# A change to a kernel

A Trainium2 kernel in raw Bass. Each change is traced through the code before it is run; then its result is given, and at the end why.

## The inputs

The reference program's inputs, by name, type and shape:

~~~text
L0_attn_hidden_states: float32 [4, 2048, 256]
L0_attn_in_proj_w: float32 [1024, 256]
L0_attn_conv_w: float32 [512, 4]
L0_attn_conv_b: float32 [512]
L0_attn_x_proj_w: float32 [96, 512]
L0_attn_dt_proj_w: float32 [512, 64]
L0_attn_dt_proj_b: float32 [512]
L0_attn_A_log: float32 [512, 16]
L0_attn_D_param: float32 [512]
L0_attn_out_proj_w: float32 [256, 512]
L0_ffn_wqkv: float32 [2, 256, 1536]
L0_ffn_q_scale: float32 [2, 64]
L0_ffn_k_scale: float32 [2, 64]
L0_ffn_wo: float32 [2, 512, 256]
L0_ffn_ln_g: float32 [2, 256]
L0_ffn_ln_b: float32 [2, 256]
L0_ffn_w1: float32 [2, 256, 1364]
L0_ffn_b1: float32 [2, 1364]
L0_ffn_w2: float32 [2, 682, 256]
L0_ffn_b2: float32 [2, 256]
L1_attn_Wq: float32 [256, 256]
L1_attn_bq: float32 [256]
L1_attn_Wk: float32 [256, 256]
L1_attn_bk: float32 [256]
L1_attn_Wv: float32 [256, 256]
L1_attn_bv: float32 [256]
L1_attn_gamma: float32 [256]
L1_attn_beta: float32 [256]
L1_ffn_gate_w: float32 [64, 256]
L1_ffn_gate_b: float32 [64]
L1_ffn_w1: float32 [64, 176, 256]
L1_ffn_w2: float32 [64, 256, 176]
L1_ffn_w3: float32 [64, 176, 256]
L1_ffn_ws1: float32 [352, 256]
L1_ffn_ws2: float32 [256, 352]
L1_ffn_ws3: float32 [352, 256]
~~~

## The kernel

This version passes the check below. Parts that the changes do not touch are left out, as marked.

~~~python
from contextlib import ExitStack
import numpy as np
import concourse.bass as bass
from concourse import mybir
from concourse.alu_op_type import AluOpType as ALU
F32 = mybir.dt.float32
BF16 = mybir.dt.bfloat16
I32 = mybir.dt.int32
ACT = mybir.ActivationFunctionType
AX = mybir.AxisListType
P = 128
B, L, D = 4, 2048, 256
T = B * L
NT = T // P
WPB = L // P
CH = 512
CT = CH // P
NC = T // CH
DH = D // P
NL = 2
H, DK = 8, 64
HK = DK // 2
INNER = H * DK
HID = int(D * 4 * 2 / 3)
# ... lines 25 to 30 left out
SLOTS = 70
NS = 5
DI, NST, WC, R = 512, 16, 4, 64
Q = DI // P
CPB = L // CH
RING = 4
NE, CAP = 64, 128
EXT = D + NE + 1
HA, DA = 16, 16
# ... lines 40 to 45 left out
KB = 0.21
BJ = -(-HID // NJ)
# ... lines 48 to 51 left out
    return c * CT + c // (WPB // CT) + 2
def tiles(ap):
    return ap.rearrange("(j p) d -> p j d", p=P)
def program(nc, A, out, book):
    xs = nc.dram_tensor("stream", [NS * SLOTS * P, D], F32).ap()
    ssm_out = nc.dram_tensor("ssm_out", [CH + T, D], F32).ap()
# ... lines 58 to 63 stand in the diff
    out_rows = out.rearrange("b t d -> (b t) d")
    def rows(stage, slot, n, shift=0):
        at = (stage * SLOTS + slot) * P + shift
        return xs[at:at + n, :]
    with ExitStack() as top:
        def const(name, shape, dt=F32):
            return top.enter_context(nc.sbuf_tensor(name, shape, dt))
        ident = const("ident", [P, P])
        identb = const("identb", [P, P], BF16)
        mhalf = const("mhalf", [P, 2 * H])
        zrow = const("zrow", [P, D])
        with nc.cleanup_on_exit(), ExitStack() as ctx:
            setup(nc, ctx, ident, identb, mhalf, zrow)
        with nc.cleanup_on_exit(), ExitStack() as ctx:
            mamba(nc, ctx, A, rows, x_in, ssm_out, ident, mhalf, zrow)
        for l in range(NL):
            with nc.cleanup_on_exit(), ExitStack() as ctx:
                attention(nc, ctx, A, rows, l, ident, identb, mhalf, xb_d)
# ... lines 82 to 92 stand in the diff
    def ps(name, cols):
        return ctx.enter_context(nc.psum_tensor(name + tag, [P, cols], F32))
    def sem(name):
        return nc.alloc_semaphore(name + tag)
    return sb, ps, sem
def setup(nc, ctx, ident, identb, mhalf, zrow):
    sb, ps, sem = allocators(nc, ctx)
    s_id0, s_id1 = sem("id0"), sem("id1")
    with nc.Block() as block:
        @block.gpsimd
        def _(pool):
            pool.memset(ident[:], 0.0)
            pool.memset(identb[:], 0.0).then_inc(s_id0, 1)
            pool.wait_ge(s_id0, 1)
            for m in (ident, identb):
                pool.affine_select(out=m[:], in_=m[:], compare_op=ALU.not_equal, fill=1.0, base=0,
                                   pattern=[[-1, P]], channel_multiplier=1).then_inc(s_id1, 1)
            pool.memset(zrow[:], 0.0)
            pool.memset(mhalf[:], -0.5)
def mamba(nc, ctx, A, rows, x_in, ssm_out, ident, mhalf, zrow):
    sb, ps, sem = allocators(nc, ctx)
    NG, BANKS, STEPS = 4, 4, Q * 4
    TILES = STEPS * 4
# ... lines 116 to 131 left out
    xT = sb("mxT", [P, DH, CH])
# ... lines 133 to 136 left out
    sz = [sb(f"sz{k}", [P, Q, CH]) for k in range(2)]
# ... lines 138 to 146 left out
    s_win, s_cw, s_w, s_x, s_sxn, s_st, s_bw, s_zeros = (
# ... lines 148 to 153 left out
    s_tr, s_inx, s_inz, s_xp, s_dt, s_ac, s_op = (sem("m_" + n) for n in ("tr", "inx", "inz", "xp", "dt", "ac", "op"))
    s_xT, s_xr, s_zr, s_u, s_sz, s_xd, s_rl, s_ea, s_ln, s_hl, s_ex, s_so = (
# ... lines 156 to 158 left out
    def kept(i):
        b, at = i // (CPB * TILES), i % (CPB * TILES)
# ... lines 161 to 165 left out
    with nc.Block() as block:
        @block.tensor
        def _(pe):
# ... lines 169 to 289 left out
        def _(act):
# ... lines 291 to 384 left out
            def save_last(i):
                if i % 4 == 0:
                    act.wait_ge(s_sc, i + 1)
                    src = hs[i // 4 % 2][:, CH - 1:CH]
                else:
                    act.wait_ge(s_hc, weighed(i))
                    src = p_h[:, (i % BANKS + 1) * CH - 1:(i % BANKS + 1) * CH]
# ... lines 392 to 468 left out
            def gate(c, q):
                dve.wait_ge(s_sz, c + 1)
                dve.wait_ge(s_ac, (c * Q + q + 1) * NG)
                dve.tensor_tensor(out=sz[c % 2][:, q], in0=p_acc[:], in1=sz[c % 2][:, q], op=ALU.mult).then_inc(s_yz, 1)
# ... lines 473 to 646 left out
def attention(nc, ctx, A, rows, l, ident, identb, mhalf, xb_d):
    sb, ps, sem = allocators(nc, ctx, f"_{l}")
# ... lines 649 to 651 left out
    base, tab = ([sb(f"{n}{k}", [P, 4, DK]) for k in range(2)] for n in ("base", "tab"))
# ... lines 653 to 669 left out
    p_qk, p_v, p_s, p_t, p_o = (ps(n, w) for n, w in (
        ("p_qk", 2 * INNER), ("p_v", INNER), ("p_s", 2 * INNER), ("p_t", 2 * INNER), ("p_o", INNER)))
# ... lines 672 to 674 left out
    s_w, s_none, s_zeros, s_zeroed = (sem(n) for n in ("a_weights", "a_none", "a_zeros", "a_zeroed"))
    s_hx, s_base, s_res, s_out = ([sem(f"a_{n}{k}") for k in range(2)] for n in ("hx", "base", "res", "out"))
# ... lines 677 to 681 left out
    s_rs, s_n2, s_n2c, s_rden, s_o, s_xo = (sem("a_" + n) for n in ("rs", "n2", "n2c", "rden", "o", "xo"))
    s_rn, s_rot, s_qsc, s_kn = (sem("a_" + n) for n in ("rn", "rot", "qsc", "kn"))
# ... lines 684 to 690 left out
    with nc.Block() as block:
# ... lines 692 to 873 left out
        def _(dve):
# ... lines 875 to 911 left out
            def rotate(f):
                k = f % 2
                tk = tab[k][:].rearrange("p (a s) c -> p a s c", a=2)
                def per_head(x, n):
                    return x.unsqueeze(2).to_broadcast([P, 2, H, n])
                dve.wait_ge(s_tab, f + 1)
                if f > 0:
                    dve.wait_ge(s_qkT, f)
                dve.wait_ge(s_sq, f + 1)
                dve.tensor_tensor(out=rc4, in0=qk4, in1=per_head(tk[:, :, 0, :], DK), op=ALU.mult)
                if f > 0:
                    dve.wait_ge(s_rot, f)
                dve.tensor_tensor(out=rs4[:, :, :, 0:HK], in0=qk4[:, :, :, HK:DK], in1=per_head(tk[:, :, 1, 0:HK], HK),
                                  op=ALU.mult)
                dve.tensor_tensor(out=rs4[:, :, :, HK:DK], in0=qk4[:, :, :, 0:HK], in1=per_head(tk[:, :, 1, HK:DK], HK),
                                  op=ALU.mult).then_inc(s_rs, 1)
                if f > 1:
                    dve.wait_ge(s_rn, f - 1)
                dve.tensor_reduce(n2[k][:], sq[:].rearrange("p (h c) -> p h c", c=DK), AX.X, ALU.add).then_inc(s_n2, 1)
                dve.wait_ge(s_n2, f + 1)
                dve.tensor_scalar(n2[k][:], n2[k][:], 1e-24, None, ALU.max).then_inc(s_n2c, 1)
# ... lines 933 to 951 left out
        def _(pool):
# ... lines 953 to 980 left out
        def _(sp):
# ... lines 982 to 1017 left out
def gated(nc, ctx, A, rows, l, ident, mhalf):
    sb, ps, sem = allocators(nc, ctx, f"_{l}")
# ... lines 1020 to 1027 left out
    st, mv, rstd = sb("gst", [P, CT, 6]), sb("gmv", [P, CT, 2]), sb("grstd", [P, CT])
    gg = [sb(f"gg{k}", [BJ, CH]) for k in range(2)]
    hid = sb("ghid", [BJ, NJ, CH])
    p_tr = ps("p_tr", DH * CH)
    p_a, p_g = ([ps(f"{n}{k}", CH) for k in range(2)] for n in ("p_a", "p_g"))
    p_y = ps("p_y", CT * D)
    s_w = sem("g_weights")
    s_h, s_r, s_out = ([sem(f"g_{n}{k}") for k in range(2)] for n in ("h", "r", "out"))
    s_tr, s_w1, s_w2, s_gelu = (sem("g_" + n) for n in ("tr", "w1", "w2", "gelu"))
    s_st, s_mv, s_var, s_rs, s_norm, s_hT, s_hid, s_y, s_rb = (
        sem("g_" + n) for n in ("st", "mv", "var", "rs", "norm", "hT", "hid", "y", "rb"))
    with nc.Block() as block:
        @block.sync
        def _(sp):
# ... lines 1042 to 1049 left out
            for j in range(NJ):
                n = BLK[j]
                sp.dma_start(w2[0:n, j, :], A["L0_ffn_w2"][l, j * BJ:j * BJ + n, :]).then_inc(s_w, 16)
                for q in range(2):
                    at = q * HID + j * BJ
# ... lines 1055 to 1073 left out
        def _(pe):
# ... lines 1075 to 1114 left out
        def _(act):
            act.wait_ge(s_w, 16 * GLOADS)
            for c in range(NC):
                for j in range(NJ):
                    n, k = BLK[j], j % 2
                    if NJ * c + j > 1:
                        act.wait_ge(s_hid, NJ * c + j - 1)
                    act.wait_ge(s_w1, NJ * c + j + 1)
                    act.activation(gg[k][0:n, :], p_g[k][0:n, :], ACT.Gelu, bias=b1[0:n, 1, j:j + 1]).then_inc(s_gelu, 1)
        @block.vector
        def _(dve):
# ... lines 1126 to 1151 left out
            def gate(c, j):
                n, k = BLK[j], j % 2
                if j == 0 and c > 0:
                    dve.wait_ge(s_w2, 2 * c)
                dve.wait_ge(s_gelu, NJ * c + j + 1)
                dve.scalar_tensor_tensor(out=hid[0:n, j], in0=p_a[k][0:n, :], scalar=b1[0:n, 0, j:j + 1],
                                         in1=gg[k][0:n, :], op0=ALU.add, op1=ALU.mult).then_inc(s_hid, 1)
            def residual(c, half):
# ... lines 1160 to 1163 left out
                dve.tensor_tensor(out=rr, in0=p_y[:, 2 * half * D:(2 * half + 2) * D], in1=rr,
                                  op=ALU.add).then_inc(s_y, 1)
# ... lines 1166 to 1168 left out
            for c in range(NC):
# ... lines 1170 to 1173 left out
                for j in range(3, NJ):
                    gate(c, j)
# ... lines 1176 to 1179 left out
        @block.gpsimd
        def _(pool):
            def rsqrt(c):
                pool.wait_ge(s_var, c + 1)
                pool.tensor_tensor(out=rstd[:], in0=rstd[:], in1=mhalf[:, 0:CT], op=ALU.pow).then_inc(s_rs, 1)
            pool.wait_ge(s_w, 16 * GLOADS)
            rsqrt(0)
            for c in range(NC):
                if c + 1 < NC:
                    rsqrt(c + 1)
                pool.wait_ge(s_r[c % 2], 16 * (c // 2 + 1))
# ... lines 1191 to 1197 stand in the diff
    st, mv, rs = sb("rst", [P, CT, 6]), sb("rmv", [P, CT, 2]), sb("rrs", [P, CT])
    xe = [sb(f"xe{k}", [P, CT, EXT]) for k in range(NX3)]
    xT = sb("rxT", [P, DH, CH])
    w_kv = sb("w_kv", [P, DH, 2 * D])
    b_kv = sb("b_kv", [P, 2 * D])
    ones = sb("ones", [P, P])
    ks = sb("rks", [P, CT, 2 * D])
    kr, kt = (sb(n, [P, CT, D]) for n in ("kr", "kt"))
    cs = sb("rcs", [P, CPB, CT, 2, D])
# ... lines 1207 to 1209 left out
    gb = sb("gb", [P, NE])
# ... lines 1211 to 1229 left out
    p_tr = ps("rp_tr", DH * CH)
    p_k = [ps(f"rp_k{k}", 2 * D) for k in range(2)]
    p_kv, p_l = ps("rp_kv", 512), ps("rp_l", 512)
    p_ks = p_kv[:, D:2 * D]
    p_h = [ps(f"rp_h{k}", CH) for k in range(2)]
# ... lines 1235 to 1241 stand in the diff
        sem("r_" + n) for n in ("tr", "kp", "kvsum", "lg", "pos", "sp", "z"))
    s_sf, s_xT, s_kg, s_lex, s_sg, s_zs = (sem("r_" + n) for n in ("sf", "xT", "kg", "lex", "sg", "zs"))
    s_sm, s_x1, s_st, s_mv, s_va, s_ln, s_ka, s_krs, s_kr, s_kvst, s_lmx, s_lsub = (
        sem("r_" + n) for n in ("sm", "mixed", "st", "mv", "va", "ln", "ka", "krs", "kr", "kvst", "lmx", "lsub"))
    s_lsum, s_lrec, s_sc, s_sb, s_m8, s_m6, s_mr, s_mkf, s_mb, s_ms, s_ma = (
        sem("r_" + n) for n in ("lsum", "lrec", "sc", "sb", "m8", "m6", "mr", "mkf", "mb", "ms", "ma"))
    s_sl, s_sw, s_s8, s_so, s_idx, s_tk, s_tw, s_sh = (
        sem("r_" + n) for n in ("sl", "sw", "s8", "so", "idx", "tk", "tw", "sh"))
    s_rs, s_onesb, s_tri, s_iota, s_tok = (sem("r_" + n) for n in ("rs", "onesb", "tri", "iota", "tok"))
    def each(t):
        return t[:].unsqueeze(2).to_broadcast([P, CT, NE])
    with nc.Block() as block:
        @block.sync
        def _(sp):
            def load_mix(f):
                k = f % 2
                if f > 1:
                    sp.wait_ge(s_sx1[k], 16 * (f // 2))
                    sp.wait_ge(s_ln, f - 1)
                sp.dma_start(f0[k][:], tiles(rows(4, chunk_slot(f), CH))).then_inc(s_x[k], 16)
                sp.dma_start(s0[k][:], tiles(ssm_out[(f + 1) * CH:(f + 2) * CH, :])).then_inc(s_x[k], 16)
                sp.dma_start(x[k][:], tiles(x_in[f * CH:(f + 1) * CH, :])).then_inc(s_x[k], 16)
            def store_sum(f):
                sp.wait_ge(s_x1, f + 1)
                sp.dma_start(tiles(x1_d[f * CH:(f + 1) * CH, :]), x[f % 2][:]).then_inc(s_sx1[f % 2], 16)
            def store_norm(f):
                sp.wait_ge(s_ln, f + 1)
                sp.dma_start(tiles(xn1_d[f * CH:(f + 1) * CH, :]),
                             xe[f % NX3][:, :, 0:D]).then_inc(s_sxn[f % NX3], 16)
            def store_kv(b):
                sp.wait_ge(s_kvst, b + 1)
                sp.dma_start(kv_d[b * P:(b + 1) * P, :], kvs[:]).then_inc(s_kvo, 16)
            load_mix(0)
            sp.dma_start(w_g[:], A["L1_ffn_gate_w"].rearrange("(c p) n -> p c n", p=P)).then_inc(s_w, 16)
            sp.dma_start(gb[:], A["L1_ffn_gate_b"].unsqueeze(0).to_broadcast([P, NE])).then_inc(s_w, 16)
            for q, a in enumerate(("L1_ffn_ws1", "L1_ffn_ws3")):
                sp.dma_start(ws13[:, :, q, :], A[a].rearrange("(c p) n -> p c n", p=P)).then_inc(s_w, 16)
            for o, a, b in ((0, "L1_attn_Wk", "L1_attn_bk"), (D, "L1_attn_Wv", "L1_attn_bv")):
                sp.dma_start(w_kv[:, :, o:o + D], A[a].rearrange("(c p) n -> p c n", p=P)).then_inc(s_w, 16)
                sp.dma_start(b_kv[:, o:o + D], A[b].unsqueeze(0).to_broadcast([P, D])).then_inc(s_w, 16)
# ... lines 1282 to 1284 left out
            sp.dma_start(kvm[:], A["c_blocks"]).then_inc(s_w, 16)
            sp.dma_start(y_d[0:1, :], zrow[0:1, :]).then_inc(s_y0, 16)
            for u in range(CPB):
                sp.dma_start(cs[:, u], A["c_rope"][u * CH:(u + 1) * CH, :].rearrange(
                    "(j p) (a d) -> p j a d", p=P, a=2)).then_inc(s_cs, 16)
            store_sum(0)
# ... lines 1291 to 1296 stand in the diff
                    store_norm(c + 1)
                if c % CPB == 0 and c > 0:
                    store_kv(c // CPB - 1)
                if c + 2 < NC:
                    store_sum(c + 2)
                sp.wait_ge(s_zs, c + 1)
                sp.dma_start(tiles(y_d[c * CH + 1:(c + 1) * CH + 1, :]), zs[:]).then_inc(s_sz, 16)
            store_kv(B - 1)
            sp.wait_ge(s_y0, 16)
            for k in range(2):
# ... lines 1307 to 1312 stand in the diff
        def _(pe):
            def turn(f):
                if f > 1:
                    pe.wait_ge(s_zs, f - 1)
                pe.wait_ge(s_ln, f + 1)
                for h in range(DH):
                    for j in range(CT):
                        ins = pe.transpose(p_tr[:, h * CH + j * P:h * CH + (j + 1) * P],
                                           xe[f % NX3][:, j, h * P:(h + 1) * P], ident[:])
                ins.then_inc(s_tr, 1)
            def gate_scores(c):
                if c > 0:
                    pe.wait_ge(s_lsub, c)
                pe.wait_ge(s_xT, c + 1)
                for j in range(CT):
                    for f in range(DH):
                        ins = pe.matmul(p_l[:, j * NE:(j + 1) * NE], xT[:, f, j * P:(j + 1) * P], w_g[:, f, :],
# ... lines 1330 to 1372 left out
            def shared_out(c):
# ... lines 1374 to 1380 left out
                ins.then_inc(s_z, 1)
# ... lines 1382 to 1400 left out
        @block.scalar
        def _(act):
            def front(f):
                act.wait_ge(s_x[f % 2], 48 * (f // 2 + 1))
                act.activation(f0[f % 2][:], f0[f % 2][:], ACT.Silu).then_inc(s_sf, 1)
            def turn(f):
                if f > 0:
# ... lines 1408 to 1413 stand in the diff
                act.wait_ge(s_ka, 4 * c + 4)
                act.activation(kg, kg, ACT.Gelu).then_inc(s_kg, 1)
            def gate_scores(c):
                if c > 0:
                    act.wait_ge(s_sc, c)
                act.wait_ge(s_lsub, c + 1)
                act.activation(lex[:], lsub[:], ACT.Exp).then_inc(s_lex, 1)
            def shared(c, j):
# ... lines 1422 to 1425 left out
                act.activation(sg[0:n, :], p_h[0][0:n, :], ACT.Silu).then_inc(s_sg, 1)
            def shared_out(c):
                if c > 0:
                    act.wait_ge(s_sz, 16 * c)
                act.wait_ge(s_z, c + 1)
                act.activation(zs[:].rearrange("p j d -> p (j d)"), p_tr[:], ACT.Copy).then_inc(s_zs, 1)
# ... lines 1432 to 1445 left out
        def _(dve):
# ... lines 1447 to 1481 left out
            def rotate(c):
                u = c % CPB
                s2, i2, o2 = (v.rearrange("p j (h two) -> p j h two", two=2) for v in (kg, cs[:, u, :, 1], kt[:]))
                if c < CPB:
                    dve.wait_ge(s_cs, 16 * CPB)
                dve.wait_ge(s_kg, c + 1)
                dve.scalar_tensor_tensor(out=kr[:], in0=kg, scalar=KB, in1=cs[:, u, :, 0], op0=ALU.add, op1=ALU.mult)
                for e in range(2):
                    ins = dve.scalar_tensor_tensor(out=o2[:, :, :, e], in0=s2[:, :, :, 1 - e], scalar=KB,
                                                   in1=i2[:, :, :, e], op0=ALU.add, op1=ALU.mult)
                ins.then_inc(s_krs, 1)
                dve.wait_ge(s_krs, c + 1)
                dve.tensor_tensor(out=kr[:], in0=kr[:], in1=kt[:], op=ALU.add).then_inc(s_kr, 1)
# ... lines 1495 to 1599 left out
        def _(pool):
# ... lines 1601 to 1632 left out
def experts(nc, ctx, A, xb_d, y_d, ident):
    sb, ps, sem = allocators(nc, ctx)
# ... lines 1635 to 1638 left out
    xT = [sb(f"exT{k}", [P, DH, P]) for k in range(2)]
# ... lines 1640 to 1644 left out
    s_x, s_w, s_add = ([sem(f"e_{n}{k}") for k in range(U)] for n in ("x", "w", "add"))
    s_tr, s_up, s_dn, s_xT, s_sg, s_far, s_idx, s_hd, s_yb = (
        sem("e_" + n) for n in ("tr", "up", "dn", "xT", "sg", "far", "idx", "hd", "yb"))
    with nc.Block() as block:
        @block.sync
        def _(sp):
            w1f, w3f, w2f = A["L1_ffn_w1"], A["L1_ffn_w3"], A["L1_ffn_w2"]
            for e in range(NE):
                k = e % U
                if e >= U:
                    sp.wait_ge(s_yb, e - U + 1)
                    sp.wait_ge(s_idx, e - U + 1)
                sp.dma_start(xe[k][:], xb_d[e * CAP:(e + 1) * CAP, :]).then_inc(s_x[k], 16)
                sp.dma_start(w13[k][:, :, 0, :], w1f[e].rearrange("(c p) i -> p c i", p=P)).then_inc(s_w[k], 16)
                sp.dma_start(w13[k][:, :, 1, :], w3f[e].rearrange("(c p) i -> p c i", p=P)).then_inc(s_w[k], 16)
                sp.dma_start(w2[k][:], w2f[e].rearrange("(c p) d -> p c d", p=EB)).then_inc(s_w[k], 16)
        @block.tensor
        def _(pe):
# ... lines 1663 to 1692 left out
        def _(act):
            for m in range(0, NE, 2):
                for e in (m, m + 1):
                    if e > 1:
                        act.wait_ge(s_up, e - 1)
                    act.wait_ge(s_tr, e + 1)
                    act.activation(xT[e % 2][:].rearrange("p f t -> p (f t)"), p_t[e % 2][:, 0:D],
                                   ACT.Copy).then_inc(s_xT, 1)
                for e in (m, m + 1):
                    if e > 1:
                        act.wait_ge(s_hd, e - 1)
                    act.wait_ge(s_up, e + 1)
                    act.activation(sg[e % 2][:].rearrange("p b t -> p (b t)"), p_g[e % 2][0:EB, 0:2 * P],
                                   ACT.Silu).then_inc(s_sg, 1)
        @block.vector
        def _(dve):
            for m in range(0, NE, 2):
                for e in (m, m + 1):
# ... lines 1711 to 1717 left out
                    dve.tensor_tensor(out=idx[k][:], in0=xe[k][:, D + NE:EXT], in1=far[k][:],
                                      op=ALU.add).then_inc(s_idx, 1)
# ... lines 1720 to 1731 left out
        @block.gpsimd
        def _(pool):
            for e in range(NE):
                k = e % U
                pool.wait_ge(s_idx, e + 1)
                pool.wait_ge(s_yb, e + 1)
                if e > 0:
                    pool.wait_ge(s_add[(e - 1) % U], 16 * ((e - 1) // U + 1))
                pool.indirect_dma_start(out=y_d, out_offset=bass.IndirectOffsetOnAxis(ap=idx[k][:], axis=0),
# ... lines 1741 to 1964 stand in the diff
    t = np.arange(L, dtype=np.float32)
    f = (t[:, None] * inv[None, :]).astype(np.float32)
    f = np.concatenate([f, f], axis=-1)
    base = ((half + np.float32(0.4 * DK)) / np.float32(1.4 * DK)).astype(np.float32)
    scale = base[None, :] ** ((t - L // 2) / np.float32(P // 2)).astype(np.float32)[:, None]
    scale = np.concatenate([scale, scale], axis=-1)
    cos, sin = np.cos(f), np.sin(f)
    sgn = np.concatenate([-np.ones(DK // 2), np.ones(DK // 2)])
    tab = np.concatenate([cos * scale, sgn * sin * scale, cos / scale, sgn * sin / scale], axis=-1)
# ... lines 1974 to 1982 left out
    blocks = (np.arange(P)[:, None] // 16 == np.arange(P)[None, :] // 16) / float(L)
# ... lines 1984 to 1995 left out
    for _ in range(2):
        nc = bacc.Bacc("TRN2", target_bir_lowering=False, num_devices=1)
        A = {k: nc.dram_tensor(f"in_{k}", v.shape, mybir.dt.from_np(v.dtype), kind="ExternalInput").ap()
             for k, v in arrays.items()}
# ... lines 2000 to 2003 left out
~~~

## The check

Each version is built for the chip and then run in the instruction-level simulator with its race detector on. The run must end, and the outputs must be finite and agree with the reference within bounds. A version can fail by a data race, a semaphore race, a deadlock, NaN or inf, wrong values, a read of memory that it has not written, or a refusal by the build. The simulator fills memory that was never written with NaN and refuses most reads of bytes that still belong to an earlier tile.

## Change 1, to the kernel above

~~~diff
--- before.py
+++ after.py
@@ -58,6 +58,7 @@
     xb_d = nc.dram_tensor("dispatched", [NE * CAP, EXT], F32).ap()
     x1_d = nc.dram_tensor("x1", [T, D], F32).ap()
     xn1_d = nc.dram_tensor("xn1", [T, D], F32).ap()
+    xt_d = nc.dram_tensor("xn_turned", [NC * P, DH * CH], F32).ap()
     y_d = nc.dram_tensor("moe_out", [T + 1, D], F32).ap()
     kv_d = nc.dram_tensor("kv", [B * P, 2 * D], F32).ap()
     x_in = A["L0_attn_hidden_states"].rearrange("b t d -> (b t) d")
@@ -82,11 +83,11 @@
             with nc.cleanup_on_exit(), ExitStack() as ctx:
                 gated(nc, ctx, A, rows, l, ident, mhalf)
         with nc.cleanup_on_exit(), ExitStack() as ctx:
-            route(nc, ctx, A, rows, x_in, ssm_out, xb_d, x1_d, xn1_d, y_d, kv_d, ident, mhalf, zrow)
+            route(nc, ctx, A, rows, x_in, ssm_out, xb_d, x1_d, xn1_d, xt_d, y_d, kv_d, ident, mhalf, zrow)
         with nc.cleanup_on_exit(), ExitStack() as ctx:
             experts(nc, ctx, A, xb_d, y_d, ident)
         with nc.cleanup_on_exit(), ExitStack() as ctx:
-            final(nc, ctx, A, x1_d, xn1_d, y_d, kv_d, out_rows, ident, mhalf)
+            final(nc, ctx, A, x1_d, xn1_d, xt_d, y_d, kv_d, out_rows, ident, mhalf)
 def allocators(nc, ctx, tag=""):
     def sb(name, shape, dt=F32):
         return ctx.enter_context(nc.sbuf_tensor(name + tag, shape, dt))
@@ -1191,7 +1192,7 @@
                 pool.tensor_tensor(out=r[c % 2][:], in0=r[c % 2][:], in1=b2[:].unsqueeze(1).to_broadcast([P, CT, D]),
                                    op=ALU.add).then_inc(s_rb, 1)
 GLOADS = 1 + 3 * NJ + 2 * DH + 1
-def route(nc, ctx, A, rows, x_in, ssm_out, xb_d, x1_d, xn1_d, y_d, kv_d, ident, mhalf, zrow):
+def route(nc, ctx, A, rows, x_in, ssm_out, xb_d, x1_d, xn1_d, xt_d, y_d, kv_d, ident, mhalf, zrow):
     sb, ps, sem = allocators(nc, ctx)
     NX3 = 3
     x, s0, f0 = ([sb(f"{n}{k}", [P, CT, D]) for k in range(2)] for n in ("rx", "rsm", "rff"))
@@ -1235,7 +1236,7 @@
     lg = p_l[:, 0:CT * NE].rearrange("p (j e) -> p j e", j=CT)
     pos = p_l[:, CT * NE:2 * CT * NE].rearrange("p (j e) -> p j e", j=CT)
     kg, vg = ks[:, :, 0:D], ks[:, :, D:2 * D]
-    s_w, s_cs, s_sz, s_kvo, s_y0 = (sem("r_" + n) for n in ("weights", "cs", "sz", "kvo", "y0"))
+    s_w, s_cs, s_sz, s_kvo, s_y0, s_sxt = (sem("r_" + n) for n in ("weights", "cs", "sz", "kvo", "y0", "sxt"))
     s_x, s_sx1 = ([sem(f"r_{n}{k}") for k in range(2)] for n in ("x", "sx1"))
     s_sxn, s_disp = ([sem(f"r_{n}{k}") for k in range(NX3)] for n in ("sxn", "disp"))
     s_tr, s_kp, s_kvsum, s_lg, s_pos, s_sp, s_z = (
@@ -1291,6 +1292,8 @@
             store_norm(0)
             store_sum(1)
             for c in range(NC):
+                sp.wait_ge(s_xT, c + 1)
+                sp.dma_start(xt_d[c * P:(c + 1) * P, :], xT[:].rearrange("p f t -> p (f t)")).then_inc(s_sxt, 16)
                 if c + 2 < NC:
                     load_mix(c + 2)
                 if c + 1 < NC:
@@ -1307,6 +1310,7 @@
                 sp.wait_ge(s_sx1[k], 16 * (NC // 2))
             for k in range(NX3):
                 sp.wait_ge(s_sxn[k], 16 * len(range(k, NC, NX3)))
+            sp.wait_ge(s_sxt, 16 * NC)
             sp.wait_ge(s_sz, 16 * NC)
             sp.wait_ge(s_kvo, 16 * B)
         @block.tensor
@@ -1408,6 +1412,7 @@
                     act.wait_ge(s_lg, f)
                     act.wait_ge(s_kp, 4 * f)
                     act.wait_ge(s_sp, NJS * f)
+                    act.wait_ge(s_sxt, 16 * f)
                 act.wait_ge(s_tr, f + 1)
                 act.activation(xT[:].rearrange("p f t -> p (f t)"), p_tr[:], ACT.Copy).then_inc(s_xT, 1)
             def keys(c):
@@ -1741,224 +1746,319 @@
                                         in_=yb[k][:], in_offset=None, bounds_check=T, oob_is_err=False,
                                         compute_op=ALU.add).then_inc(s_add[k], 16)
             pool.wait_ge(s_add[(NE - 1) % U], 16 * (NE // U))
-def final(nc, ctx, A, x1_d, xn1_d, y_d, kv_d, out_rows, ident, mhalf):
+def final(nc, ctx, A, x1_d, xn1_d, xt_d, y_d, kv_d, out_rows, ident, mhalf):
     sb, ps, sem = allocators(nc, ctx)
-    xn, x1, ym = ([sb(f"{n}{k}", [P, CT, D]) for k in range(CPB)] for n in ("fxn", "fx1", "fym"))
+    NB, HH = 4, HA // DH
+    xn, x1, ym = ([sb(f"{n}{k}", [P, CT, D]) for k in range(NB)] for n in ("fxn", "fx1", "fym"))
+    xT = [sb(f"fxT{k}", [P, DH, CH]) for k in range(2)]
     cs = [sb(f"fcs{k}", [P, CT, 2, D]) for k in range(2)]
-    kv = sb("fkv", [P, 2 * D])
-    xT = sb("fxT", [P, DH, CH])
-    w_q = sb("w_q", [P, DH, D])
-    b_q = sb("b_q", [1, D])
-    ones = sb("fones", [1, P])
+    tab = sb("ftab", [P, CPB, 2, DH, CH])
+    kv = [sb(f"fkv{k}", [P, 2 * D]) for k in range(2)]
+    km = [sb(f"fkm{k}", [P, DH, HH]) for k in range(2)]
+    ksum, cst = sb("fksum", [P, HA]), [sb(f"fcst{k}", [P, HA]) for k in range(2)]
+    blk = sb("fblk", [P, P])
+    w_q = [sb(f"w_q{k}", [P, DH, D]) for k in range(2)]
+    brow = [sb(f"fbrow{k}", [P, D]) for k in range(2)]
+    b_q = sb("b_q", [P, 2 * DH])
     gam, bet = sb("gam", [P, D]), sb("bet", [P, D])
-    qg, qr, s1_ = ([sb(f"{n}{k}", [P, CT, D]) for k in range(2)] for n in ("qg", "qr", "fs1"))
-    qt = sb("qt", [P, CT, D])
-    qrT = sb("qrT", [P, DH, CH])
-    zt = sb("zt", [P, CT, D])
-    zz, rz = sb("zz", [P, CT * HA]), sb("rz", [P, CT * HA])
-    o = sb("fo", [P, CT, D])
-    st, mv, rs = sb("fst", [P, CT, 6]), sb("fmv", [P, CT, 2]), sb("frs", [P, CT])
-    p_tr, p_q, p_t2, p_o = (ps(n, CT * D) for n in ("fp_tr", "fp_q", "fp_t2", "fp_o"))
-    s_w, s_kv, s_ones = (sem("f_" + n) for n in ("weights", "kv", "ones"))
-    s_xn, s_x1, s_ym = ([sem(f"f_{n}{k}") for k in range(CPB)] for n in ("xn", "x1", "ym"))
-    s_cs, s_out = ([sem(f"f_{n}{k}") for k in range(2)] for n in ("cs", "out"))
-    s_tr, s_qp, s_t2, s_o, s_xT, s_qg, s_qrT, s_sy = (
-        sem("f_" + n) for n in ("tr", "qp", "t2", "o", "xT", "qg", "qrT", "sy"))
-    s_qa, s_qrs, s_zz, s_ze, s_rz, s_os, s_re, s_st, s_mv, s_va, s_ln, s_ga, s_be, s_sy1 = (
-        sem("f_" + n) for n in ("qa", "qrs", "zz", "ze", "rz", "os", "re", "st", "mv", "va", "ln", "ga", "be", "sy1"))
-    s_qr, s_zt, s_rs, s_fin = (sem("f_" + n) for n in ("qr", "zt", "rs", "fin"))
+    qT = [[sb(f"fqT{k}{a}", [P, DH, CH]) for a in range(2)] for k in range(2)]
+    rot = [[sb(f"frot{k}{a}", [P, DH, CH]) for a in range(2)] for k in range(2)]
+    zz, rz = sb("zz", [P, CT, HA]), sb("rz", [P, CT, HA])
+    o, g1, g2, s1 = ([sb(f"{n}{k}", [P, CT, D]) for k in range(2)] for n in ("fo", "fg1", "fg2", "fs1"))
+    st = sb("fst", [P, CT, 6])
+    mv, rs = ([sb(f"{n}{k}", [P, CT, w]) for k in range(2)] for n, w in (("fmv", 2), ("frs", 1)))
+    p_q = [ps(f"fp_q{k}", CH) for k in range(4)]
+    p_o, p_z, p_x = ps("fp_o", CT * D), ps("fp_z", 512), ps("fp_x", 512)
+    s_w, s_blk, s_kv = sem("f_weights"), sem("f_blk"), [sem(f"f_kv{k}") for k in range(2)]
+    s_xn, s_x1, s_ym = ([sem(f"f_{n}{k}") for k in range(NB)] for n in ("xn", "x1", "ym"))
+    s_xT, s_cs, s_out = ([sem(f"f_{n}{k}") for k in range(2)] for n in ("xT", "cs", "out"))
+    s_swap, s_bias, s_bq, s_kmt, s_km, s_ksum, s_cst = (
+        sem("f_" + n) for n in ("swap", "bias", "bq", "kmt", "km", "ksum", "cst"))
+    s_fill, s_empty, s_z, s_o, s_sy = (sem("f_" + n) for n in ("fill", "empty", "z", "o", "sy"))
+    s_rot, s_zz, s_rz, s_os, s_re, s_st, s_mv, s_va, s_rs, s_g1, s_gb, s_g2, s_t, s_fin = (
+        sem("f_" + n) for n in ("rot", "zz", "rz", "os", "re", "st", "mv", "va", "rs", "g1", "gb", "g2", "t", "fin"))
+    def fills(c):
+        return 4 * (min(c, CPB - 1) + 1 + c)
     with nc.Block() as block:
         @block.sync
         def _(sp):
-            def loads(f):
-                k, rowsf = f % CPB, slice(f * CH, (f + 1) * CH)
-                if f >= CPB:
-                    sp.wait_ge(s_fin, f - CPB + 1)
+            def load_cs(u):
+                if u > 1:
+                    sp.wait_ge(s_fill, fills(u - 2))
+                sp.dma_start(cs[u % 2][:], A["c_rope"][u * CH:(u + 1) * CH, :].rearrange(
+                    "(j p) (a d) -> p j a d", p=P, a=2)).then_inc(s_cs[u % 2], 16)
+            def load_turned(f):
+                if f > 1:
+                    sp.wait_ge(s_fill, fills(f - 2) + 4)
+                sp.dma_start(xT[f % 2][:].rearrange("p f t -> p (f t)"),
+                             xt_d[f * P:(f + 1) * P, :]).then_inc(s_xT[f % 2], 16)
+            def load_rows(f):
+                k, rowsf = f % NB, slice(f * CH, (f + 1) * CH)
+                if f >= NB:
+                    sp.wait_ge(s_fin, f - NB + 1)
+                sp.dma_start(ym[k][:], tiles(y_d[f * CH + 1:(f + 1) * CH + 1, :])).then_inc(s_ym[k], 16)
                 sp.dma_start(xn[k][:], tiles(xn1_d[rowsf, :])).then_inc(s_xn[k], 16)
-                if f > 1:
-                    sp.wait_ge(s_qrs, f - 1)
-                sp.dma_start(cs[f % 2][:], A["c_rope"][k * CH:(k + 1) * CH, :].rearrange(
-                    "(j p) (a d) -> p j a d", p=P, a=2)).then_inc(s_cs[f % 2], 16)
                 sp.dma_start(x1[k][:], tiles(x1_d[rowsf, :])).then_inc(s_x1[k], 16)
-                sp.dma_start(ym[k][:], tiles(y_d[f * CH + 1:(f + 1) * CH + 1, :])).then_inc(s_ym[k], 16)
-            sp.dma_start(w_q[:], A["L1_attn_Wq"].rearrange("(c p) n -> p c n", p=P)).then_inc(s_w, 16)
-            sp.dma_start(b_q[:], A["L1_attn_bq"].unsqueeze(0)).then_inc(s_w, 16)
-            sp.dma_start(gam[:], A["L1_attn_gamma"].unsqueeze(0).to_broadcast([P, D])).then_inc(s_w, 16)
-            sp.dma_start(bet[:], A["L1_attn_beta"].unsqueeze(0).to_broadcast([P, D])).then_inc(s_w, 16)
-            loads(0)
-            loads(1)
+            def load_kv(b):
+                if b > 1:
+                    sp.wait_ge(s_o, CPB * (b - 1))
+                    sp.wait_ge(s_cst, b - 1)
+                sp.dma_start(kv[b % 2][:], kv_d[b * P:(b + 1) * P, :]).then_inc(s_kv[b % 2], 16)
+            load_cs(0)
+            sp.dma_start(w_q[0][:], A["L1_attn_Wq"].rearrange("(c p) n -> p c n", p=P)).then_inc(s_w, 16)
+            sp.dma_start(brow[0][:], A["L1_attn_bq"].unsqueeze(0).to_broadcast([P, D])).then_inc(s_w, 16)
+            load_turned(0)
+            sp.dma_start(blk[:], A["c_blocks"]).then_inc(s_blk, 16)
+            load_kv(0)
+            load_rows(0)
+            sp.dma_start(gam[:], A["L1_attn_gamma"].unsqueeze(0).to_broadcast([P, D])).then_inc(s_blk, 16)
+            sp.dma_start(bet[:], A["L1_attn_beta"].unsqueeze(0).to_broadcast([P, D])).then_inc(s_blk, 16)
+            load_cs(1)
+            load_turned(1)
+            load_rows(1)
+            load_kv(1)
+            load_rows(2)
             for c in range(NC):
-                if c % CPB == 0:
-                    b = c // CPB
-                    if b > 0:
-                        sp.wait_ge(s_zt, c)
-                        sp.wait_ge(s_o, c)
-                    sp.dma_start(kv[:], kv_d[b * P:(b + 1) * P, :]).then_inc(s_kv, 16)
+                if c + 2 < CPB:
+                    load_cs(c + 2)
                 if c + 2 < NC:
-                    loads(c + 2)
+                    load_turned(c + 2)
+                if c + 3 < NC:
+                    load_rows(c + 3)
+                if c % CPB == 0 and 0 < c < NC - CPB:
+                    load_kv(c // CPB + 1)
                 sp.wait_ge(s_fin, c + 1)
-                sp.dma_start(tiles(out_rows[c * CH:(c + 1) * CH, :]), s1_[c % 2][:]).then_inc(s_out[c % 2], 16)
+                sp.dma_start(tiles(out_rows[c * CH:(c + 1) * CH, :]), s1[c % 2][:]).then_inc(s_out[c % 2], 16)
             for k in range(2):
                 sp.wait_ge(s_out[k], 16 * (NC // 2))
         @block.tensor
         def _(pe):
-            def queries(f):
-                if f > 0:
-                    pe.wait_ge(s_xT, f)
-                pe.wait_ge(s_xn[f % CPB], 16 * (f // CPB + 1))
-                for h in range(DH):
-                    for j in range(CT):
-                        ins = pe.transpose(p_tr[:, h * CH + j * P:h * CH + (j + 1) * P],
-                                           xn[f % CPB][:, j, h * P:(h + 1) * P], ident[:])
-                ins.then_inc(s_tr, 1)
-                if f > 0:
-                    pe.wait_ge(s_qg, f)
-                pe.wait_ge(s_xT, f + 1)
-                for j in range(CT):
-                    dst = p_q[:, j * D:(j + 1) * D]
+            def turn_tables(u):
+                pe.wait_ge(s_cs[u % 2], 16 * (u // 2 + 1))
+                for a in range(2):
+                    for f in range(DH):
+                        q = 2 * a + f
+                        if u > 0:
+                            pe.wait_ge(s_empty, fills(u - 1) + q + 1)
+                        for j in range(CT):
+                            ins = pe.transpose(p_q[q][:, j * P:(j + 1) * P], cs[u % 2][:, j, a, f * P:(f + 1) * P], ident[:])
+                        ins.then_inc(s_fill, 1)
+            def queries(c):
+                pe.wait_ge(s_xT[c % 2], 16 * (c // 2 + 1))
+                for q in range(4):
+                    pe.wait_ge(s_empty, fills(c) - 4 + q + 1)
+                    f = q % 2
                     for h in range(DH):
-                        pe.matmul(dst, xT[:, h, j * P:(j + 1) * P], w_q[:, h, :], start=(h == 0), stop=False)
-                    ins = pe.matmul(dst, ones[0:1, :], b_q[:], start=False, stop=True)
-                ins.then_inc(s_qp, 1)
+                        ins = pe.matmul(p_q[q][:], w_q[q // 2][:, h, f * P:(f + 1) * P], xT[c % 2][:, h, :],
+                                        start=(h == 0), stop=(h == DH - 1))
+                    ins.then_inc(s_fill, 1)
+            def key_means(b):
+                pe.wait_ge(s_kv[b % 2], 16 * (b // 2 + 1))
+                if b > 0:
+                    pe.wait_ge(s_km, b)
+                for f in range(DH):
+                    ins = pe.transpose(p_x[:, f * P:(f + 1) * P], kv[b % 2][:, D + f * P:D + (f + 1) * P], ident[:])
+                ins.then_inc(s_kmt, 1)
             def attend(c):
-                if c > 0:
-                    pe.wait_ge(s_qrT, c)
-                pe.wait_ge(s_qr, c + 1)
-                for f in range(DH):
-                    for j in range(CT):
-                        ins = pe.transpose(p_t2[:, f * CH + j * P:f * CH + (j + 1) * P],
-                                           qr[c % 2][:, j, f * P:(f + 1) * P], ident[:])
-                ins.then_inc(s_t2, 1)
-                if c % CPB == 0:
-                    pe.wait_ge(s_kv, 16 * (c // CPB + 1))
+                b, k = c // CPB, c % 2
+                pe.wait_ge(s_empty, fills(c) + 4)
+                pe.wait_ge(s_km, b + 1)
+                if c > 1:
+                    pe.wait_ge(s_zz, c - 1)
+                for j in range(CT):
+                    for f in range(DH):
+                        at = k * CT * HA + j * HA + f * HH
+                        ins = pe.matmul(p_z[:, at:at + HH], qT[k][0][:, f, j * P:(j + 1) * P], km[b % 2][:, f, :],
+                                        start=True, stop=True)
+                ins.then_inc(s_z, 1)
                 if c > 0:
                     pe.wait_ge(s_os, c)
-                pe.wait_ge(s_qrT, c + 1)
+                pe.wait_ge(s_rot, c + 1)
                 for j in range(CT):
                     for f in range(DH):
                         at = j * D + f * P
-                        ins = pe.matmul(p_o[:, at:at + P], qrT[:, f, j * P:(j + 1) * P], kv[:, f * P:(f + 1) * P],
-                                        start=True, stop=True)
+                        for a in range(2):
+                            ins = pe.matmul(p_o[:, at:at + P], rot[k][a][:, f, j * P:(j + 1) * P],
+                                            kv[b % 2][:, f * P:(f + 1) * P], start=(a == 0), stop=(a == 1))
                 ins.then_inc(s_o, 1)
-            pe.wait_ge(s_ones, 1)
-            pe.wait_ge(s_w, 64)
+            turn_tables(0)
+            pe.wait_ge(s_w, 32)
+            pe.wait_ge(s_swap, 2)
+            for k in range(2):
+                for f in range(DH):
+                    ins = pe.transpose(p_x[:, (2 * k + f) * P:(2 * k + f + 1) * P], brow[k][:, f * P:(f + 1) * P], ident[:])
+            ins.then_inc(s_bias, 1)
             queries(0)
+            pe.wait_ge(s_bq, 1)
+            key_means(0)
             for c in range(NC):
+                if c + 1 < CPB:
+                    turn_tables(c + 1)
                 if c + 1 < NC:
                     queries(c + 1)
+                if c % CPB == 2 and c // CPB + 1 < B:
+                    key_means(c // CPB + 1)
                 attend(c)
         @block.scalar
         def _(act):
-            def queries(f):
-                if f > 0:
-                    act.wait_ge(s_qp, f)
-                act.wait_ge(s_tr, f + 1)
-                act.activation(xT[:].rearrange("p f t -> p (f t)"), p_tr[:], ACT.Copy).then_inc(s_xT, 1)
+            def keep_tables(u):
+                for q in range(4):
+                    act.wait_ge(s_fill, fills(u) - 4 + q + 1)
+                    act.activation(tab[:, u, q // 2, q % 2, :], p_q[q][:], ACT.Copy).then_inc(s_empty, 1)
+            def queries(c):
+                k = c % 2
+                if c > 1:
+                    act.wait_ge(s_z, c - 1)
+                    act.wait_ge(s_rot, c - 1)
+                for q in range(4):
+                    act.wait_ge(s_fill, fills(c) + q + 1)
+                    act.activation(qT[k][q // 2][:, q % 2, :], p_q[q][:], ACT.Gelu,
+                                   bias=b_q[:, q:q + 1]).then_inc(s_empty, 1)
+            def gates(c):
+                act.wait_ge(s_ym[c % NB], 16 * (c // NB + 1))
+                act.activation(ym[c % NB][:], ym[c % NB][:], ACT.Silu).then_inc(s_sy, 1)
+            keep_tables(0)
+            act.wait_ge(s_bias, 1)
+            act.activation(b_q[:], p_x[:].rearrange("p (q t) -> p q t", t=P)[:, :, 0], ACT.Copy).then_inc(s_bq, 1)
+            act.wait_ge(s_bq, 1)
+            queries(0)
+            gates(0)
+            for c in range(NC):
+                if c + 1 < CPB:
+                    keep_tables(c + 1)
+                if c + 1 < NC:
+                    queries(c + 1)
+                    gates(c + 1)
+        @block.vector
+        def _(dve):
+            def rotate(f):
+                k, u = f % 2, f % CPB
                 if f > 1:
-                    act.wait_ge(s_zt, f - 1)
-                act.wait_ge(s_qp, f + 1)
-                act.activation(qg[f % 2][:].rearrange("p j d -> p (j d)"), p_q[:], ACT.Gelu).then_inc(s_qg, 1)
-            def attend(c):
+                    dve.wait_ge(s_o, f - 1)
+                dve.wait_ge(s_empty, fills(f) + 4)
+                for a in range(2):
+                    ins = dve.scalar_tensor_tensor(out=rot[k][a][:], in0=qT[k][a][:], scalar=KB, in1=tab[:, u, a],
+                                                   op0=ALU.add, op1=ALU.mult)
+                ins.then_inc(s_rot, 1)
+            def key_means(b):
+                k = b % 2
+                if b > 1:
+                    dve.wait_ge(s_z, CPB * (b - 1))
+                dve.wait_ge(s_kmt, b + 1)
+                for f in range(DH):
+                    ins = dve.scalar_tensor_tensor(out=km[k][:, f, :], in0=p_x[:, f * P:f * P + HH], scalar=float(L),
+                                                   in1=blk[:].rearrange("p (h c) -> p h c", c=DA)[:, :, 0],
+                                                   op0=ALU.mult, op1=ALU.mult)
+                ins.then_inc(s_km, 1)
+                if b > 0:
+                    dve.wait_ge(s_cst, b)
+                dve.tensor_reduce(ksum[:], kv[k][:, D:2 * D].rearrange("p (h c) -> p h c", c=DA), AX.X,
+                                  ALU.add).then_inc(s_ksum, 1)
+                dve.wait_ge(s_ksum, b + 1)
+                if b > 1:
+                    dve.wait_ge(s_zz, CPB * (b - 1))
+                dve.tensor_scalar(cst[k][:], ksum[:], KB, 1e-6, ALU.mult, ALU.add).then_inc(s_cst, 1)
+            def normaliser(c):
+                b = c // CPB
                 if c > 0:
-                    act.wait_ge(s_o, c)
-                act.wait_ge(s_t2, c + 1)
-                act.activation(qrT[:].rearrange("p f t -> p (f t)"), p_t2[:], ACT.Copy).then_inc(s_qrT, 1)
-                act.wait_ge(s_ym[c % CPB], 16 * (c // CPB + 1))
-                act.activation(ym[c % CPB][:], ym[c % CPB][:], ACT.Silu).then_inc(s_sy, 1)
-            queries(0)
+                    dve.wait_ge(s_rz, c)
+                dve.wait_ge(s_cst, b + 1)
+                dve.wait_ge(s_z, c + 1)
+                dve.tensor_tensor(out=zz[:], in0=p_z[:, (c % 2) * CT * HA:(c % 2 + 1) * CT * HA].rearrange(
+                    "p (j h) -> p j h", j=CT), in1=cst[b % 2][:].unsqueeze(1).to_broadcast([P, CT, HA]),
+                    op=ALU.add).then_inc(s_zz, 1)
+                if c > 0:
+                    dve.wait_ge(s_os, c)
+                dve.wait_ge(s_zz, c + 1)
+                dve.reciprocal(rz[:], zz[:]).then_inc(s_rz, 1)
+                if c > 1:
+                    dve.wait_ge(s_t, c - 1)
+                dve.wait_ge(s_rz, c + 1)
+                dve.wait_ge(s_o, c + 1)
+                dve.tensor_tensor(out=o[c % 2][:].rearrange("p j (h c) -> p (j h) c", c=DA),
+                                  in0=p_o[:].rearrange("p (h c) -> p h c", c=DA),
+                                  in1=rz[:].rearrange("p j h -> p (j h)").unsqueeze(2).to_broadcast([P, CT * HA, DA]),
+                                  op=ALU.mult).then_inc(s_os, 1)
+            def gate(c):
+                if c > 1:
+                    dve.wait_ge(s_t, c - 1)
+                dve.wait_ge(s_sy, c + 1)
+                dve.tensor_tensor(out=g1[c % 2][:], in0=ym[c % NB][:], in1=gam[:].unsqueeze(1).to_broadcast([P, CT, D]),
+                                  op=ALU.mult).then_inc(s_g1, 1)
+            def moments(c):
+                k = c % 2
+                dve.wait_ge(s_re, c + 1)
+                if c > 0:
+                    dve.wait_ge(s_mv, c)
+                for j in range(CT):
+                    ins = dve.bn_stats(st[:, j], o[k][:, j])
+                ins.then_inc(s_st, 1)
+                dve.wait_ge(s_st, c + 1)
+                if c > 1:
+                    dve.wait_ge(s_fin, c - 1)
+                for j in range(CT):
+                    ins = dve.bn_aggr(mv[k][:, j], st[:, j])
+                ins.then_inc(s_mv, 1)
+                dve.wait_ge(s_mv, c + 1)
+                dve.tensor_scalar(rs[k][:], mv[k][:, :, 1:2], 1e-12, None, ALU.add).then_inc(s_va, 1)
+            def finish(c):
+                k = c % 2
+                if c > 1:
+                    dve.wait_ge(s_out[k], 16 * (c // 2))
+                dve.wait_ge(s_g1, c + 1)
+                dve.wait_ge(s_mv, c + 1)
+                for j in range(CT):
+                    ins = dve.scalar_tensor_tensor(out=s1[k][:, j], in0=o[k][:, j], scalar=mv[k][:, j, 0:1],
+                                                   in1=g1[k][:, j], op0=ALU.subtract, op1=ALU.mult)
+                ins.then_inc(s_t, 1)
+                dve.wait_ge(s_t, c + 1)
+                dve.wait_ge(s_rs, c + 1)
+                dve.wait_ge(s_g2, c + 1)
+                for j in range(CT):
+                    ins = dve.scalar_tensor_tensor(out=s1[k][:, j], in0=s1[k][:, j], scalar=rs[k][:, j, 0:1],
+                                                   in1=g2[k][:, j], op0=ALU.mult, op1=ALU.add)
+                ins.then_inc(s_fin, 1)
+            dve.wait_ge(s_w, 32)
+            for src, dst in ((w_q[0][:].rearrange("p h (n two) -> p h n two", two=2),
+                              w_q[1][:].rearrange("p h (n two) -> p h n two", two=2)),
+                             (brow[0][:].unsqueeze(1).rearrange("p a (n two) -> p a n two", two=2),
+                              brow[1][:].unsqueeze(1).rearrange("p a (n two) -> p a n two", two=2))):
+                for e in range(2):
+                    ins = dve.tensor_copy(dst[:, :, :, e], src[:, :, :, 1 - e])
+                ins.then_inc(s_swap, 1)
+            dve.wait_ge(s_blk, 48)
+            key_means(0)
+            rotate(0)
             for c in range(NC):
                 if c + 1 < NC:
-                    queries(c + 1)
-                attend(c)
-        @block.vector
-        def _(dve):
-            def queries(f):
-                k = f % 2
-                s2, i2, o2 = (v.rearrange("p j (h two) -> p j h two", two=2) for v in (qg[k][:], cs[k][:, :, 1], qt[:]))
-                dve.wait_ge(s_qg, f + 1)
-                dve.tensor_scalar(qg[k][:], qg[k][:], KB, None, ALU.add).then_inc(s_qa, 1)
-                dve.wait_ge(s_cs[k], 16 * (f // 2 + 1))
-                if f > 1:
-                    dve.wait_ge(s_t2, f - 1)
-                if f > 0:
-                    dve.wait_ge(s_qr, f)
-                dve.wait_ge(s_qa, f + 1)
-                dve.tensor_tensor(out=qr[k][:], in0=qg[k][:], in1=cs[k][:, :, 0], op=ALU.mult)
-                for e in range(2):
-                    ins = dve.tensor_tensor(out=o2[:, :, :, e], in0=s2[:, :, :, 1 - e], in1=i2[:, :, :, e], op=ALU.mult)
-                ins.then_inc(s_qrs, 1)
-            def attend(c):
-                s1, u = s1_[c % 2], c % CPB
-                dve.wait_ge(s_zt, c + 1)
-                dve.tensor_reduce(zz[:], zt[:].rearrange("p j (h c) -> p (j h) c", c=DA), AX.X, ALU.add).then_inc(s_zz, 1)
-                dve.wait_ge(s_zz, c + 1)
-                dve.tensor_scalar(zz[:], zz[:], 1e-6, None, ALU.add).then_inc(s_ze, 1)
-                dve.wait_ge(s_ze, c + 1)
-                dve.reciprocal(rz[:], zz[:]).then_inc(s_rz, 1)
-                dve.wait_ge(s_rz, c + 1)
-                dve.wait_ge(s_o, c + 1)
-                dve.tensor_tensor(out=o[:].rearrange("p j (h c) -> p (j h) c", c=DA),
-                                  in0=p_o[:].rearrange("p (h c) -> p h c", c=DA),
-                                  in1=rz[:].unsqueeze(2).to_broadcast([P, CT * HA, DA]), op=ALU.mult).then_inc(s_os, 1)
-                dve.wait_ge(s_xn[u], 16 * (c // CPB + 1))
-                dve.wait_ge(s_os, c + 1)
-                dve.tensor_tensor(out=o[:], in0=o[:], in1=xn[u][:], op=ALU.add).then_inc(s_re, 1)
-                dve.wait_ge(s_re, c + 1)
-                for j in range(CT):
-                    ins = dve.bn_stats(st[:, j], o[:, j])
-                ins.then_inc(s_st, 1)
-                dve.wait_ge(s_st, c + 1)
-                for j in range(CT):
-                    ins = dve.bn_aggr(mv[:, j], st[:, j])
-                ins.then_inc(s_mv, 1)
-                dve.wait_ge(s_mv, c + 1)
-                dve.tensor_scalar(rs[:], mv[:, :, 1], 1e-12, None, ALU.add).then_inc(s_va, 1)
-                if c > 1:
-                    dve.wait_ge(s_out[c % 2], 16 * (c // 2))
-                dve.wait_ge(s_rs, c + 1)
-                for j in range(CT):
-                    ins = dve.tensor_scalar(s1[:, j], o[:, j], mv[:, j, 0:1], rs[:, j:j + 1], ALU.subtract, ALU.mult)
-                ins.then_inc(s_ln, 1)
-                dve.wait_ge(s_ln, c + 1)
-                dve.tensor_tensor(out=s1[:], in0=s1[:], in1=gam[:].unsqueeze(1).to_broadcast([P, CT, D]),
-                                  op=ALU.mult).then_inc(s_ga, 1)
-                dve.wait_ge(s_ga, c + 1)
-                dve.tensor_tensor(out=s1[:], in0=s1[:], in1=bet[:].unsqueeze(1).to_broadcast([P, CT, D]),
-                                  op=ALU.add).then_inc(s_be, 1)
-                dve.wait_ge(s_be, c + 1)
-                dve.wait_ge(s_sy, c + 1)
-                dve.tensor_tensor(out=s1[:], in0=s1[:], in1=ym[u][:], op=ALU.mult).then_inc(s_sy1, 1)
-            dve.memset(ones[:], 1.0).then_inc(s_ones, 1)
-            dve.wait_ge(s_w, 64)
-            queries(0)
-            for c in range(NC):
-                if c + 1 < NC:
-                    queries(c + 1)
-                attend(c)
+                    rotate(c + 1)
+                if c % CPB == 2 and c // CPB + 1 < B:
+                    key_means(c // CPB + 1)
+                normaliser(c)
+                if c > 0:
+                    finish(c - 1)
+                gate(c)
+                moments(c)
+            finish(NC - 1)
         @block.gpsimd
         def _(pool):
-            def queries(f):
-                pool.wait_ge(s_qrs, f + 1)
-                pool.tensor_tensor(out=qr[f % 2][:], in0=qr[f % 2][:], in1=qt[:], op=ALU.add).then_inc(s_qr, 1)
-            def attend(c):
-                s1, u = s1_[c % 2], c % CPB
-                if c % CPB == 0:
-                    pool.wait_ge(s_kv, 16 * (c // CPB + 1))
-                if c > 0:
-                    pool.wait_ge(s_zz, c)
-                pool.wait_ge(s_qa, c + 1)
-                pool.tensor_tensor(out=zt[:], in0=qg[c % 2][:], in1=kv[:, D:2 * D].unsqueeze(1).to_broadcast([P, CT, D]),
-                                   op=ALU.mult).then_inc(s_zt, 1)
+            pool.wait_ge(s_blk, 48)
+            for c in range(NC):
+                k, u = c % 2, c % NB
+                if c > 1:
+                    pool.wait_ge(s_fin, c - 1)
+                pool.wait_ge(s_sy, c + 1)
+                pool.tensor_tensor(out=g2[k][:], in0=ym[u][:], in1=bet[:].unsqueeze(1).to_broadcast([P, CT, D]),
+                                   op=ALU.mult).then_inc(s_gb, 1)
+                pool.wait_ge(s_xn[u], 16 * (c // NB + 1))
+                pool.wait_ge(s_os, c + 1)
+                pool.tensor_tensor(out=o[k][:], in0=o[k][:], in1=xn[u][:], op=ALU.add).then_inc(s_re, 1)
+                pool.wait_ge(s_x1[u], 16 * (c // NB + 1))
+                pool.wait_ge(s_gb, c + 1)
+                pool.tensor_tensor(out=g2[k][:], in0=g2[k][:], in1=x1[u][:], op=ALU.add).then_inc(s_g2, 1)
                 pool.wait_ge(s_va, c + 1)
-                pool.tensor_tensor(out=rs[:], in0=rs[:], in1=mhalf[:, 0:CT], op=ALU.pow).then_inc(s_rs, 1)
-                pool.wait_ge(s_x1[u], 16 * (c // CPB + 1))
-                pool.wait_ge(s_sy1, c + 1)
-                pool.tensor_tensor(out=s1[:], in0=s1[:], in1=x1[u][:], op=ALU.add).then_inc(s_fin, 1)
-            queries(0)
-            for c in range(NC):
-                if c + 1 < NC:
-                    queries(c + 1)
-                attend(c)
+                pool.tensor_tensor(out=rs[k][:].rearrange("p j a -> p (j a)"), in0=rs[k][:].rearrange("p j a -> p (j a)"),
+                                   in1=mhalf[:, 0:CT], op=ALU.pow).then_inc(s_rs, 1)
 def _constants():
     half = np.arange(0, DK, 2, dtype=np.float32)
     inv = (1.0 / 10000.0 ** (half / DK)).astype(np.float32)
~~~

### Trace

1. Hunks in order.
- New DRAM tensor `xt_d`, [2048, 1024], passed to `route` and `final`.
- `route`: new semaphore `s_sxt`. SP stores `xT` to `xt_d` per chunk after `s_xT`, with a last wait at `16 * NC`. ACT `turn` waits `s_sxt >= 16 * f`.
- `final` is rewritten. New SBUF: `xT[2]`, `tab`, `kv[2]`, `km`, `ksum`, `cst`, `blk`, `w_q[2]`, `brow`, `b_q`, `qT`, `rot`, `o`, `g1`, `g2`, `s1`. PSUM: `p_q[4]`, `p_o`, `p_z`, `p_x`. New counters `s_fill` and `s_empty` with `fills(c)`.
- Constants: NC=16, CT=4, CPB=4, DH=2, HH=8.

2. SBUF of `final`, KiB per partition. A [P,CT,D] tile is 4.
- xn/x1/ym 48, xT 8, cs 16, tab 32, kv 4, w_q 4, brow 2, gam/bet 2, qT 16, rot 16, o/g1/g2/s1 32. Sum 180.
- Small tiles add about 1.6 and the top constants about 1.8. The total is about 183.5, well under 208.
- PSUM: 4 + 2 + 1 + 1 = 8 banks, an exact fit.

3. `s_sxt` in `route`. Can two stores be in flight on it? Store c needs `s_xT >= c+1`, which is ACT `turn(c)`, and that waits `s_sxt >= 16c`. So one store is in flight at a time, and `xT` is not overwritten under it.

Is there a cycle? SP blocks at trip c until `turn(c)`. That needs `s_ln >= c+1`, hence `load_mix(c)`, issued at trip c-2 or before the loop. PE `turn(c)` needs `s_zs >= c-1`, which needs the `zs` store of c-3, also issued earlier. ACT `turn(c+1)` needs store c, the first item of trip c, reached after `s_zs >= c`. That is a cycle only if `turn(c+1)` stood before `shared_out(c-1)` on ACT, but PE `turn(c+1)` already waits `s_zs >= c`. The main loops are left out; the printed waits give no cycle.

4. `fills`: 4, 12, 20, 28, 32, 36, … PE order is tables0 (fills 1-4), q0 (5-8), tables1 (9-12), q1 (13-16), tables2, q2 (21-24), tables3 (25-28), q3 (29-32), q4 (33-36). So `queries(c)` occupies fills(c)+1..+4.
- `turn_tables(1)` waits `s_empty >= 4+q+1`, the drain of q0.
- `queries(4)` waits 28+q+1, the drain of q3.
- ACT follows the same order, and `keep_tables(1)` waits 8+q+1. Counts agree.
- `load_cs(2)` waits fills(0)=4. `load_turned(2)` waits 8, the end of q0. Both are right.

5. Shared DMA semaphores. `s_w` has two DMAs and is waited at 32 only. `s_blk` has three and is waited at 48 only. `gam` is read by DVE and `bet` by Pool, each after 48.

6. Bank `p_x`. The bias transposes wait `s_swap >= 2`. ACT reads after `s_bias`. `key_means(0)` on PE follows `s_bq >= 1`, and later ones wait `s_km >= b`. Each access is ordered. All 512 columns are written before the strided read. `b_q[:, q]` is `brow[q//2]` block q%2, matching `w_q[q // 2]` with f = q%2.

7. Bank `p_z`. Both halves lie in one bank: `at = k * CT * HA + ...` gives columns 0-63 for even c and 64-127 for odd c. PE `attend(c)` waits only `s_zz >= c - 1`, the DVE read of chunk c-2. Can the PE writes for chunk c overlap the DVE read for chunk c-1?
- c=1: PE order is … `attend(0)`, `turn_tables(2)`, `queries(2)`, `attend(1)`. The z matmuls of `attend(1)` wait `s_empty >= 16` and `s_km >= 1`, and there is no `s_zz` wait for c=1.
- The wait `s_os >= 1`, which would imply `s_zz >= 1`, comes after the z matmuls.
- Does an earlier PE wait imply it? In `attend(0)`, `s_rot >= 1` is `rotate(0)`, which precedes `normaliser(0)` on DVE. `turn_tables(2)` and `queries(2)` wait `s_empty` up to 16 and 20, that is ACT q1 and `keep_tables(2)`. Neither waits on DVE, since ACT `queries(1)` has no `s_rot` wait.
- In the other direction, the DVE read in `normaliser(0)` waits `s_z >= 1` only, and nothing holds it until z(1) ends.
- Middle trip c=6: the last DVE knowledge on PE comes from `attend(5)`, with `s_os >= 5` (normaliser 4) and `s_rot >= 6`. `rotate(5)` precedes `normaliser(4)`. `queries(7)` waits the drain of ACT q6, which waited `s_rot >= 5`. So `normaliser(5)` is unordered with z(6).
- The Trainium skill, page "PSUM — Partial Sum Buffer", states that two engines on one bank and quadrant collide even on disjoint columns, and that guards go by bank. All 128 partitions are used.

This is an unordered PE write against a DVE read in one bank, on every trip from c=1.

8. Other new accesses.
- `p_o`: PE waits `s_os >= c`, DVE waits `s_o >= c+1`. Each pair of accumulating matmuls finishes before the next `start`.
- `qT[k]`: ACT waits `s_z` and `s_rot >= c-1`. `rot[k]`: DVE waits `s_o >= f-1`.
- `kv`: `load_kv(2)` at c=4 waits `s_o >= 4` and `s_cst >= 1`. It is needed at c=6. It is issued at c=4 and c=8, so b=2 and b=3 are loaded.
- `km[k]` waits `s_z >= 4(b-1)`, and `cst[k]` waits `s_zz`.
- `o[k]`: `normaliser(c)` waits `s_t >= c-1`, from `finish(c-2)` issued in trip c-1.
- `ym`, `xn`, `x1` reload after `s_fin`, which follows `s_g1`, `s_g2` and `s_re`.
- `g2`, `mv` and `rs` wait `s_fin >= c-1`. `zz` and `rz` wait `s_rz` and `s_os`.
- Pool(c) needs `s_os`, then `s_va`, and DVE `moments(c)` needs `s_re`, which Pool issues before its `s_va` wait. No cycle.

9. Values.
- Rotation: the old form was q·cos + swap(q)·sin. The new form gets swap(q) from pair-swapped weights and bias, and sums the two terms in PSUM. Equal.
- Normaliser: the old code broadcast `kv[:, D:2D]` over tokens on partitions, so every row is equal and the transposed columns 0:HH are all the key mean. `blk[p, 16h] * L` is 1 where p//16 = h. The `KB` term enters through `cst`. Equal.
- Output: (o−mean)·rs·γ·y + β·y + x1, as before.
- Pool touches no PSUM, and each DVE instruction has at most one PSUM input.

10. Space, counts, deadlock and values close. One fault remains: `p_z` is guarded by address halves inside one bank, so the z matmuls of chunk c are unordered with the DVE read of chunk c-1. In time the DVE read is likely to end before PE reaches z(c), because 16 transposes or several long matmuls lie between them. A detector working on time overlap or on bytes could therefore miss it. A detector working on ordering by bank reports it at c=1. The forecast is a PSUM bank race, with a pass as the second possibility.

Verdict before the run: it fails with a data race (chance of passing: 36 in 100).

### Result

The version failed with a data race.

~~~text
PsumBankConflict: PSUM bank conflict (core 0): PE WRITE(fp_z) and the earlier DVE READ(fp_z) both use PSUM bank 6, partitions 0-31, and nothing orders them: the earlier instruction is DVE instruction #7301 and engine PE is only synchronized with DVE instructions through #7298.
Prior Instruction I-54881 : DVE TensorTensor wait:S[f_z]>=1 out=[dt.float32@zz_set:[[64, 128], [1, 64]]] in=[dt.float32@fp_z_set:[[512, 128], [1, 64]], dt.float32@fcst0_set:[[16, 128], [0, 4], [1, 16]]] op=AluOpType.add  update:S[f_zz]++1
Current Instruction I-54000 :  PE Matmult wait:S[f_km]>=1 out=[dt.float32@fp_z_set+64:[[512, 128], [1, 8]]] in=[dt.float32@fkm0_set:[[16, 128], [1, 8]], dt.float32@fqT10_set:[[1024, 128], [1, 128]]] start_tensor_calc=True stop_tensor_calc=True tile_size=(128, 128) tile_position=(0, 0) 
~~~

## Trying a fix

Step 7 found it. The message's PE write at `fp_z_set+64` is chunk 1's half of `p_z`; DVE #7301, signalling `f_z`>=1 to `f_zz`, is chunk 0's read, while PE knows DVE only through #7298. PE must wait for chunk c-1's read; no PSUM bank is spare.

~~~diff
--- before.py
+++ after.py
@@ -1864,6 +1864,6 @@
                 pe.wait_ge(s_empty, fills(c) + 4)
                 pe.wait_ge(s_km, b + 1)
-                if c > 1:
-                    pe.wait_ge(s_zz, c - 1)
+                if c > 0:
+                    pe.wait_ge(s_zz, c)
                 for j in range(CT):
                     for f in range(DH):
~~~

With `s_zz >= c`, every DVE read of `p_z` through chunk c-1 ends before chunk c's first z matmul; DVE's `s_z` wait orders the other direction. No deadlock is added: PE already waits `s_os >= c` a few lines later, and `s_os` follows `s_zz` in `normaliser`. Counts and space are unchanged. The other banks recount as ordered, so a pass is likely; a later fault hidden by this early stop is the remaining risk. Chance of passing: 88 in 100.

The patched version passed the check.

The pass confirms that the wait orders the reported pair and that no further fault shows in this check; the patched version was not run on a chip. The patch cures the fault. At chunks 2 to 14 the z matmuls were already ordered after the read of the chunk before, so the wait adds an order only at chunks 1 and 15. With every z matmul after that read, the two column halves of `p_z` have no use. No other printed place needs mending.

## Why change 1 failed

Two engines on one PSUM bank and quadrant collide even on disjoint columns, by the Trainium skill, page "PSUM — Partial Sum Buffer", so guards go by bank. Before the change no such pair existed here: Pool formed the products in `zt` and DVE reduced them, all in SBUF. By that page a chip is harmed when the two overlap: status 1004 and wrong reads (not run).

The trace in hindsight. Step 7 decided it; its c=1 case is the reported pair.

Step 7 is false in "`normaliser(5)` is unordered with z(6)" and "on every trip from c=1". PE `queries(7)` precedes `attend(6)` and waits `s_xT[1] >= 64`, the DMA of `load_turned(7)`. SP issues it in trip 5, after `s_fin >= 5`, from `finish(4)`, which follows `normaliser(5)` on DVE. That chain orders c=2 to 14; only c=1 and c=15 are open (the failing run stopped at c=1). So step 7's premise "the last DVE knowledge on PE comes from `attend(5)`" is false too, and step 10 repeats the error where it calls the z matmuls of chunk c unordered for every c.

The result settles step 10's doubt: the detector goes by ordering per bank. Step 3 rested on left-out loops and step 9 on inferred contents of `kv`; the patched version keeps that code and passes, so both hold in the simulator.

To carry over. When a change double-buffers a PSUM result as two column halves of one tensor, check whether both halves share a 2 KiB bank; if so, the matmul must be ordered, by its own wait or by a chain of waits, after every earlier access that another engine makes to that bank in the quadrants it writes, not only after the accesses to its own half. Test the first and last trips separately, since middle trips can be ordered by chains through DMA issue.
